# A change to a kernel

A Trainium2 kernel in raw Bass. Each change is traced through the code before it is run; then its result is given, and at the end why.

## The inputs

From the reference program:

~~~python
kernel_name = 'mk_decoder_preln_d2_seqx_r8_c05b1f'
~~~

The reference program's inputs, by name, type and shape:

~~~text
x: float32 [4, 256, 256]
ctx_512: float32 [4, 256, 64]
L0_attn_log_decay: float32 [16]
L0_attn_Wq: float32 [256, 256]
L0_attn_Wk: float32 [256, 256]
L0_attn_Wv: float32 [256, 256]
L0_attn_Wo: float32 [256, 256]
L0_attn_Wg1: float32 [256, 16]
L0_attn_Wg2: float32 [16, 256]
L0_attn_norm_w: float32 [256]
L0_xattn_W: float32 [1, 128]
L0_xattn_b: float32 [1]
L0_ffn_gate_w: float32 [16, 256]
L0_ffn_w1: float32 [16, 352, 256]
L0_ffn_w2: float32 [16, 256, 176]
L0_ffn_shared_w1: float32 [704, 256]
L0_ffn_shared_w2: float32 [256, 352]
L1_attn_wq: float32 [256, 256]
L1_attn_wk: float32 [256, 256]
L1_attn_wv: float32 [256, 256]
L1_attn_wo: float32 [256, 256]
L1_xattn_Wq: float32 [2048, 256]
L1_xattn_w_kc_q: float32 [16, 128, 192]
L1_xattn_w_kc_kv: float32 [16, 128, 64]
L1_xattn_W_qr: float32 [16, 192, 64]
L1_xattn_W_kr: float32 [16, 64, 64]
L1_xattn_Wo: float32 [256, 2048]
L1_ffn_gate_w: float32 [16, 256]
L1_ffn_w13: float32 [16, 352, 256]
L1_ffn_w2: float32 [16, 256, 176]
L1_ffn_sw13: float32 [704, 256]
L1_ffn_sw2: float32 [256, 352]
~~~

## The kernel

This version passes the check below. Parts that the changes do not touch are left out, as marked.

~~~python
from contextlib import ExitStack
import numpy as np
import concourse.bass as bass
from concourse import mybir
F32 = mybir.dt.float32
F32R = mybir.dt.float32r
BF16 = mybir.dt.bfloat16
ALU = mybir.AluOpType
ACT = mybir.ActivationFunctionType
AX = mybir.AxisListType.X
P = 128
D = 256
NB, SEQ = 4, 256
TILES = NB * SEQ // P
KD = D // P
HEADS, HD = 16, 16
# ... lines 17 to 29 left out
def pack_layout():
    at, n = {}, 0
    for name, width in (("wq", 4 * D), ("kcq", 4 * XQ), ("qrT", 2 * 4 * LO), ("krT", 4 * XC), ("kckv", 4 * XC), ("woT", 4 * D)):
# ... lines 33 to 36 left out
def cx_layout():
    at, n = {}, 0
    for name, width in (("cosq", 3 * 2 * SEQ), ("sinq", 3 * 2 * SEQ), ("coskv", SEQ), ("sinkv", SEQ)):
        at[name] = (n, n + width)
        n += width
    return at, n
CX, CX_W = cx_layout()
def const_layout():
# ... lines 45 to 51 stand in the diff
CONST, CONST_W = const_layout()
CONST_FIRST = CONST["odd"][1]
def build(nc, d, out):
    with ExitStack() as ctx:
        def sb(name, shape, dt=F32, c=ctx):
            return c.enter_context(nc.sbuf_tensor(name, shape, dt))
        def sem(name):
            return ctx.enter_context(nc.semaphore(name))
        ps = ctx.enter_context(nc.psum_tensor("ps", [P, 8, 512], F32))
        X = sb("X", [P, TILES, D])
        xn = sb("xn", [P, TILES, D])
# ... lines 63 to 71 left out
        def k(name):
            a, b = CONST[name]
            return cst[:, a:b]
        ident = k("ident")
        neg_qs = k("neg_qs")
        a_ctx = ctx.enter_context(ExitStack())
        wqkv0 = sb("wqkv0", [P, 3, KD, D])
        wg1 = sb("wg1", [P, KD, HD])
        wg2 = sb("wg2", [HD, KD, 128])
        wo = sb("wo", [P, 2, KD, D])
        normw = sb("normw", [P, KD])
# ... lines 83 to 90 stand in the diff
            kE = sb("kE", [P, NB, 2, SEQ], c=phase)
            kO = sb("kO", [P, NB, 2, SEQ], c=phase)
# ... lines 93 to 99 stand in the diff
                DT = sb("DT", [P, HEADS, SEQ], c=layer0)
                g1S = sb("g1S", [HD, NB, SEQ], c=layer0)
                sgate = sb("sgate", [P, NB, 512], c=layer0)
                sq = sb("sq", [P, 512], c=layer0)
                rms = sb("rms", [P, 512], c=layer0)
                xb_c = sb("xb_c", [64, NB, SEQ], c=layer0)
                xb_w = sb("xb_w", [64, 129], c=layer0)
                xb_a = sb("xb_a", [P, TILES], c=layer0)
                xsig = sb("xsig", [P, TILES, SEQ], c=layer0)
                rrec = sb("rrec", [P, 2, SEQ], c=layer0)
            with ExitStack() as layer1:
# ... lines 111 to 113 left out
                prec_r = sb("prec_r", [P, 32, HD], c=layer1)
                Q = sb("Q", [P, 3, 2, 512], c=layer1)
        phase = ExitStack()
        with phase:
            xTh = sb("xTh", [P, KD, 2, HALF], F32R, c=phase)
            xTl = sb("xTl", [P, KD, 2, HALF], F32R, c=phase)
# ... lines 120 to 128 left out
            expert_rows = sb("expert_rows", [64, 128], F32R, c=phase)
# ... lines 130 to 142 left out
        with phase:
# ... lines 144 to 157 left out
            probs_q = sb("probs_q", [P, 2, 2, 2, 2, SEQ], c=phase)
            probs_t = sb("probs_t", [P, 2, 2, 512], c=phase)
            contexts_sb = sb("contexts_sb", [P, 2, SEQ], c=phase)
            with ExitStack() as weights:
                wx = sb("wx", [P, 2, XPACK], c=weights)
            kvh = sb("kvh", [P, NB, SEQ], F32R, c=phase)
            kvl = sb("kvl", [P, NB, SEQ], F32R, c=phase)
            tSl = sb("tSl", [P, 2, SEQ], F32R, c=phase)
# ... lines 166 to 168 left out
        x_loaded = [sem(f"x_loaded{b}") for b in range(NB)]
        first_const, const_loaded = sem("first_const"), sem("const_loaded")
        wq_loaded, wkv_loaded, wg_loaded, wo_loaded, w1_loaded, xb_loaded, xb_b_loaded = map(
            sem, ("wq_loaded", "wkv_loaded", "wg_loaded", "wo_loaded", "w1_loaded", "xb_loaded", "xb_b_loaded"))
        x_done, x_part = sem("x_done"), sem("x_part")
        norm_stats, norm_var, norm_ln, norm_rstd, norm_done = map(sem, ("norm_stats", "norm_var", "norm_ln", "norm_rstd", "norm_done"))
        eps_ready = sem("eps_ready")
        setup_v = sem("setup_v")
        dt_exp = sem("dt_exp")
        dt_ready = sem("dt_ready")
# ... lines 179 to 185 stand in the diff
            sem, ("pe_o", "og_ready", "sq_ready", "pe_ss", "rms_ready", "rec_ready", "on_ready", "pe_out"))
        pe_xb, pe_xa, xa_ready, xsig_ready, xsig_scaled, xb_part = map(sem, ("pe_xb", "pe_xa", "xa_ready", "xsig_ready", "xsig_scaled", "xb_part"))
        out_done = sem("out_done")
        wx_in = [sem(f"wx_in{u}") for u in range(2)]
        cx_in, kvc_in = sem("cx_in"), sem("kvc_in")
        (x_zeroed, kv_products, kv_rotated, pe_kv_tokens, kv_tokens_copied, pe_merged_q, merged_q_copied, pe_merged_s, merged_s_copied, pe_merged_o, merged_o_copied, pe_latent, rope_products, latent_rotated, pe_operand, operand_hi, pe_xscores, xmax_done,
         probs_scaled, pe_probs_t, probs_t_by_vector, probs_t_by_scalar, operand_lo, kv_hi, kv_lo, xprobs_done, pe_contexts, sums_inverted, contexts_copied, pe_xout) = map(sem, (
            "x_zeroed", "kv_products", "kv_rotated", "pe_kv_tokens", "kv_tokens_copied", "pe_merged_q", "merged_q_copied", "pe_merged_s", "merged_s_copied", "pe_merged_o", "merged_o_copied", "pe_latent", "rope_products", "latent_rotated", "pe_operand",
            "operand_hi", "pe_xscores", "xmax_done", "probs_scaled", "pe_probs_t", "probs_t_by_vector", "probs_t_by_scalar", "operand_lo", "kv_hi", "kv_lo", "xprobs_done", "pe_contexts", "sums_inverted", "contexts_copied", "pe_xout"))
        ld_loaded = sem("ld_loaded")
        pad_ready = sem("pad_ready")
        pe_ffn_xt, xt_hi, xt_lo, pe_logits, logits_copied, pe_logits_tok, logits_shifted, logits_exp, router_steps, pe_combine_t, combine_hi, combine_lo = map(
            sem, ("pe_ffn_xt", "xt_hi", "xt_lo", "pe_logits", "logits_copied", "pe_logits_tok", "logits_shifted", "logits_exp", "router_steps", "pe_combine_t", "combine_hi", "combine_lo"))
        router_w_in = sem("router_w_in")
        ffn_filled, expert_rows_ready, pe_row_shares, row_shares_copied = map(sem, ("ffn_filled", "expert_rows_ready", "pe_row_shares", "row_shares_copied"))
        raw_in = [[sem(f"raw_in{l}_{u}") for u in range(RING)] for l in range(2)]
        w_hi, w_lo = [[sem(f"{n}{l}") for l in range(2)] for n in ("w_hi", "w_lo")]
        pe_gate_part, pe_up_part, silu_done, gated, weighted, act_hi, act_lo, pe_down = [
            [sem(f"{n}{l}") for l in range(2)] for n in ("pe_gate_part", "pe_up_part", "silu_done", "gated", "weighted", "act_hi", "act_lo", "pe_down")]
        y_copied, pe_y_tokens = sem("y_copied"), sem("pe_y_tokens")
# ... lines 206 to 208 left out
        HALVES = 2 * NB
        STEPS = 3 * HALVES
        def step_scores(n):
            return ps[:, 4 + 2 * (n % 2):6 + 2 * (n % 2), :]
        def by_group(tile, b, half, m):
            return tile[:, b % 2, 8 * half:8 * half + 8, :].rearrange("p (i m e) q -> p i m e q", i=2, m=2)[:, :, m]
# ... lines 215 to 220 stand in the diff
        def value_columns(t):
            return vpad[:, t, :].rearrange("p (h c) -> p h c", h=HEADS)[:, :, 0:HD]
        def value_weights(t, m, g, e):
            at = 64 * (4 * m + g) + HD * e
            return vpad[:, t, at:at + 32]
# ... lines 226 to 231 left out
        def xscore_bank(ab):
            return 3 + ab
        def turned_bank(ab):
            return 5 + ab
        CONTEXT_BANK = 5
        def half_chunk(last, u):
            return (u % RING, u // RING) if last else (u // 2, u % 2)
        def y_bank(t):
            return (7, 0, 5, 4)[t // 2]
        def blocks(eng):
            yield 0, False
            with eng.Fori(1, CHUNKS // RING - 1) as i:
                yield i, False
            yield CHUNKS // RING - 1, True
        @block.sync
        def _(sp):
            xf = d["x"].rearrange("b n d -> (b n) d").rearrange("(t p) d -> p t d", p=P)
# ... lines 249 to 265 left out
            sp.dma_start(wqkv1[:, :, :, :], d["wqkv1"]).then_inc(w1_loaded, 16)
# ... lines 267 to 296 left out
        def _(v):
# ... lines 298 to 314 left out
            def normalise(n, b):
                v.wait_ge(norm_rstd, norm_seq(n, b) + 1)
                for t in (2 * b, 2 * b + 1):
                    v.tensor_scalar(xn[:, t, :], X[:, t, :], mv[:, t, 0:1], rstd[:, t:t + 1],
                                    ALU.subtract, ALU.mult).then_inc(norm_done, 1)
# ... lines 320 to 331 stand in the diff
            def spread_reciprocals(b):
                v.wait_ge(rec_ready, NB + b + 1)
                if b >= 1:
                    v.wait_ge(pe_ss, NB + b)
                v.tensor_copy(prec_r[:, :, :], prec_q[:, :].unsqueeze(2).to_broadcast([P, 32, HD])).then_inc(spread_ready, 1)
            def scaled(l, b):
                if b >= 1:
                    v.wait_ge(pe_out, NB * l + b)
                if l == 0:
# ... lines 341 to 343 left out
                    for m in range(2):
                        v.scalar_tensor_tensor(on[:, m, :], og[:, b % 2, m, :], normw[:, m:m + 1], rrec[:, m, :], ALU.mult, ALU.mult).then_inc(on_ready, 1)
                else:
                    v.wait_ge(pe_ss, NB + b + 1)
                    v.wait_ge(og_ready, NB + b + 1)
                    v.tensor_tensor(flat(on[:, :, :]), flat(og[:, b % 2]), ps[:, RECIPROCAL_BANK, :], ALU.mult).then_inc(on_ready, 2)
            def add_out(l, b):
                v.wait_ge(pe_out, NB * l + b + 1)
                for t in range(2):
                    v.tensor_tensor(X[:, 2 * b + t, :], X[:, 2 * b + t, :], ps[:, out_bank(l, b), 256 * t:256 * t + 256], ALU.add).then_inc(
                        x_done if l else x_part, 1)
            def bilinear(b):
                for t in (2 * b, 2 * b + 1):
                    v.wait_ge(xb_part, t + 1)
                    v.wait_ge(norm_done, 2 * norm_seq(1, b) + t % 2 + 1)
                    v.scalar_tensor_tensor(X[:, t, :], xn[:, t, :], 1.0 - 0.6, xsig[:, t, :], ALU.mult, ALU.add).then_inc(x_done, 2)
            def decayed(n):
                v.wait_ge(pe_s, n + 1)
                b, half, k = n // 6, n // 3 % 2, n % 3
                if k == 0:
                    v.tensor_tensor(P1[:, b % 2, 8 * half:8 * half + 8, :], step_scores(n).rearrange("p i (h q) -> p (i h) q", h=4),
                                    DT[:, 8 * half:8 * half + 8, 0:128], ALU.mult).then_inc(p_done, 1)
                else:
                    v.tensor_tensor(by_group(P0, b, half, k - 1), step_scores(n).rearrange("p i (e q) -> p i e q", e=2),
                                    DT[:, 8 * half:8 * half + 8, :].rearrange("p (i m e) q -> p i m e q", i=2, m=2)[:, :, k - 1], ALU.mult).then_inc(p_done, 1)
            def row_max(n):
                v.wait_ge(pe_s, STEPS + n + 1)
# ... lines 371 to 373 left out
            def copy_transposed(n):
                v.wait_ge(pe_ta, n + 1)
                b, half, k = n // 6, n // 3 % 2, n % 3
                if k == 0:
                    v.tensor_copy(P0[:, b % 2, 8 * half:8 * half + 4, 0:128], ps[:, 2, :].rearrange("p (h q) -> p h q", h=4)).then_inc(ta_copied, 1)
                else:
                    v.tensor_copy(by_group(P0, b, half, k - 1)[:, :, :, 128:256], ps[:, 2, :].rearrange("p (i e q) -> p i e q", i=2, e=2)).then_inc(ta_copied, 1)
            def attention0():
                for turn in range(HALVES + 4):
# ... lines 383 to 385 left out
                    for k in range(3):
# ... lines 387 to 392 left out
                        if n == 3:
                            v.wait_ge(const_loaded, 16)
                            v.tensor_copy(identb[:, :], ident).then_inc(setup_v, 1)
# ... lines 396 to 404 left out
                        if at == (1, 1) and 0 <= b < NB:
                            v.wait_ge(pe_o, b + 1)
                            v.wait_ge(gate_ready, b + 1)
                            v.scalar_tensor_tensor(flat(og[:, b % 2]), sgate[:, b, :], 1.0, ps[:, value_bank(0, b), :], ALU.add, ALU.mult).then_inc(og_ready, 1)
# ... lines 409 to 438 left out
            def experts(l):
# ... lines 440 to 447 left out
                for i, last in blocks(v):
                    for u in range(2 * RING):
# ... lines 450 to 454 left out
                        else:
# ... lines 456 to 458 left out
                            v.tensor_tensor(shared_gate[:, u % 2, :], silu_g[:, u % 2, :], row_shares[:, hf, :], ALU.mult).then_inc(gated[l], 1)
                            v.wait_ge(gated[l], n + 1 - SHARED_N)
                        v.wait_ge(pe_up_part[l], n + 1)
                        v.tensor_tensor(weighted_h[:, u % 2, :], ps[:, 5 + u % 2, :], gate[:, u % 2, :], ALU.mult).then_inc(weighted[l], 1)
# ... lines 463 to 482 left out
            def add_experts(l, hf):
                for t in range(4 * hf, 4 * hf + 4):
                    v.wait_ge(pe_y_tokens, 4 * l + t // 2 + 1)
                    v.tensor_tensor(X[:, t, :], X[:, t, :], ps[:, y_bank(t), 256 * (t % 2):256 * (t % 2) + 256], ALU.add).then_inc(x_done, 1)
                    if l == 0 and t % 2:
                        norm_statistics(3, t // 2)
            def router_maxima(l):
# ... lines 490 to 494 left out
                v.tensor_tensor(logits_s[:, :, :].rearrange("p (q h) e -> p q h e", h=2), lg, by_tile.unsqueeze(3).to_broadcast([P, 4, 2, E]), ALU.add).then_inc(logits_shifted, 1)
            def router_probabilities(l):
                base = ROUTER_STEPS * l
                v.wait_ge(logits_exp, l + 1)
                v.tensor_reduce(softmax_den[:, 0, :], exp_logits[:, :, :], AX, ALU.add).then_inc(router_steps, 1)
# ... lines 500 to 503 left out
                v.tensor_tensor(prob[:, :, 0:E], exp_logits[:, :, :], softmax_den[:, 1, :].unsqueeze(2).to_broadcast([P, TILES, E]), ALU.mult).then_inc(router_steps, 1)
                v.wait_ge(router_steps, base + 5)
            def router_choice(l):
# ... lines 507 to 517 left out
                if l == 1:
                    v.tensor_reduce(softmax_den[:, 0, :], comb[:, :, 0:E], AX, ALU.add).then_inc(router_steps, 1)
                    v.wait_ge(router_steps, base + 24)
                    v.tensor_scalar(softmax_den[:, 0, :], softmax_den[:, 0, :], 1e-20, None, ALU.add).then_inc(router_steps, 1)
# ... lines 522 to 524 left out
                    v.tensor_tensor(comb[:, :, 0:E], comb[:, :, 0:E], softmax_den[:, 1, :].unsqueeze(2).to_broadcast([P, TILES, E]), ALU.mult).then_inc(router_steps, 1)
# ... lines 526 to 528 left out
            def cross():
                v.wait_ge(x_done, 8 * 4)
                def rope(w, j):
# ... lines 532 to 535 left out
                    v.tensor_tensor(r1[:, j, :], ps[:, n % 2, :], kx("cosq")[:, 512 * TILE_ORDER[j]:512 * TILE_ORDER[j] + 512], ALU.mult).then_inc(rope_products, 1)
                    v.tensor_tensor(r2[:, j, :], ps[:, n % 2, :], kx("sinq")[:, 512 * TILE_ORDER[j]:512 * TILE_ORDER[j] + 512], ALU.mult).then_inc(rope_products, 1)
                gm = k("gmask").rearrange("p (j e) -> p j e", j=3)
                for hg in range(GROUPS):
                    if hg == 2:
                        v.wait_ge(kvc_in, 32)
                        for j, tab in enumerate(("coskv", "sinkv")):
                            v.tensor_tensor(kvc[:, j, :, :], kvc[:, j, :, :], kx(tab).unsqueeze(1).to_broadcast([P, NB, SEQ]), ALU.mult).then_inc(kv_products, 1)
                        v.wait_ge(kv_products, 2)
                        v.tensor_tensor(kvT[:, :, :], kvc[:, 0, :, :], kvc[:, 1, :, :], ALU.add).then_inc(kv_rotated, 1)
# ... lines 546 to 550 left out
                    for part in range(2):
                        v.wait_ge(pe_merged_s, 2 * hg + part + 1)
                        for piece, j, e in ((0, 0, 0), (0, 0, 1), (1, 1, 0), (2, 1, 1), (3, 2, 0), (3, 2, 1)):
                            col = XC * ((j + e) % 2)
                            v.tensor_scalar(merged_s[:, hg, part, piece, col:col + XC], ps[:, 4 + part, 128 * j + XC * e:128 * j + XC * e + XC],
                                            gm[:, j, e:e + 1], None, ALU.mult).then_inc(merged_s_copied, 1)
# ... lines 557 to 578 left out
                def add_output(b):
                    v.wait_ge(pe_xout, GROUPS * (b + 1))
                    for t in range(2):
                        v.tensor_tensor(X[:, 2 * b + t, :], X[:, 2 * b + t, :], ps[:, 7, 256 * t:256 * t + 256], ALU.add).then_inc(x_done, 1)
# ... lines 583 to 616 left out
            v.tensor_scalar(xb_a[:, :], ps[:, XA_BANK, 0:TILES], xb_b[:, 0:1], 0.5, ALU.add, ALU.mult).then_inc(xa_ready, 1)
# ... lines 618 to 625 left out
        def _(a):
            def norm(n, b):
# ... lines 628 to 632 left out
                a.activation(rstd[:, 2 * b:2 * b + 2], lnvar[:, 2 * b:2 * b + 2], ACT.Exp, scale=-0.5).then_inc(norm_rstd, 1)
            def decay(heads):
                for h in heads:
                    a.activation(DT[:, 4 * (h // 2 % 4) + 2 * (h // 8) + h % 2, :], k("dist"), ACT.Exp, scale=ld_bc[:, h:h + 1]).then_inc(dt_exp, 1)
            def transposed_tokens(i, b):
                a.wait_ge(pe_xt, i + 1)
                a.activation(xT4[:, :, b, :], ps[:, 7 if i >= NB else PIECE_BANK["x"], :].rearrange("p (k s) -> p k s", k=KD), ACT.Copy).then_inc(xt_ready, 1)
            def attention0():
# ... lines 641 to 654 left out
                a.preload_act_table_set(LN_EXP)
                norm(0, 2)
                norm(0, 3)
                decay(range(4, 8))
                decay(range(12, 16))
# ... lines 660 to 666 stand in the diff
                        norm(2, b - 2)
                    if c < NB:
                        queries(c)
                        keys(c)
                        if period == 0:
# ... lines 672 to 678 stand in the diff
                        values(c)
                    if 0 <= b < NB:
                        a.wait_ge(og_ready, b + 1)
                        a.activation(sq[:, :], og[:, b % 2].rearrange("p m s -> p (m s)"), ACT.Square).then_inc(sq_ready, 1)
                    if c < NB:
# ... lines 684 to 688 left out
            def root(b):
                a.wait_ge(pe_ss, b + 1)
                a.activation(rms[:, :], ps[:, value_bank(0, b), :], ACT.Ln, bias=eps4[:, 0:1], scale=1.0 / HD).then_inc(rms_ready, 1)
                a.wait_ge(rms_ready, b + 1)
                a.activation(rrec[:, :, :].rearrange("p m s -> p (m s)"), rms[:, :], ACT.Exp, scale=-0.5).then_inc(rec_ready, 1)
            def queries(b):
                a.wait_ge(pe_q, b + 1)
                a.activation(qT[:, b].rearrange("p m s -> p (m s)"), ps[:, PIECE_BANK["q"], :], ACT.Silu).then_inc(q_ready, 1)
            def keys(b):
                a.wait_ge(pe_k, b + 1)
                a.activation(kE[:, b].rearrange("p m s -> p (m s)"), ps[:, PIECE_BANK["k"], :], ACT.Silu, scale=k("even")).then_inc(k_ready, 1)
                a.activation(kO[:, b].rearrange("p m s -> p (m s)"), ps[:, PIECE_BANK["k"], :], ACT.Silu, scale=k("odd")).then_inc(k_ready, 1)
            def values(b):
                a.wait_ge(pe_v, b + 1)
                if b == 0:
                    a.wait_ge(pad_ready, 1)
                for st in range(2):
                    a.activation(value_columns(2 * b + st), ps[:, PIECE_BANK["v"], 256 * st:256 * st + 256].rearrange("p (h e) -> p h e", h=HEADS), ACT.Silu).then_inc(v_ready, 1)
            def gate_inner(b):
                a.wait_ge(pe_g1, b + 1)
                a.activation(g1S[:, b, :], ps[0:HD, PIECE_BANK["g1"], 0:SEQ], ACT.Copy).then_inc(g1_ready, 1)
            def gate(b):
                a.wait_ge(pe_gate, b + 1)
                a.activation(sgate[:, b, :], ps[:, PIECE_BANK["gate"], :], ACT.Tanh, scale=0.5).then_inc(gate_ready, 1)
            def links(pair):
                a.wait_ge(pe_xb, pair + 1)
                a.wait_ge(xa_ready, 1)
                for t in range(4):
                    b = 2 * pair + t // 2
                    a.activation(xsig[:, 2 * b + t % 2, :], ps[:, XB_BANK[pair], 256 * (b % 2):256 * (b % 2) + 256], ACT.Tanh,
                                 scale=0.5, bias=xb_a[:, 2 * b + t % 2:2 * b + t % 2 + 1]).then_inc(xsig_ready, 1)
            def attention1():
                transposed_tokens(NB, 0)
                norm(3, 2)
                for b in range(NB):
                    if b + 1 < NB:
                        transposed_tokens(NB + b + 1, b + 1)
                    if b == 0:
                        norm(3, 3)
                    if b == 0:
                        a.wait_ge(pad_ready, 2)
                    a.wait_ge(pe_v, NB + b + 1)
# ... lines 731 to 736 stand in the diff
                        if 2 <= n < STEPS + 2:
# ... lines 738 to 743 stand in the diff
                            a.activation(og[:, b % 2].rearrange("p m s -> p (m s)"), ps[:, value_bank(1, b), :], ACT.Copy).then_inc(og_ready, 1)
                        if (turn, k) == (HALVES, 1):
                            norm(4, 0)
                            norm(4, 1)
# ... lines 748 to 753 stand in the diff
                if n % 6 == 0 and b >= 2:
                    a.wait_ge(rec_ready, NB + b - 1)
                heads, width = (4, 128) if k == 0 else (2, 256)
                for i in range(2):
                    for h in range(heads):
                        m, e = divmod(h, 2) if k == 0 else (k - 1, h)
                        at = (0 if k == 0 else 16) + 8 * m + 2 * (2 * half + i) + e
# ... lines 761 to 763 left out
            def copy_transposed(n):
                a.wait_ge(pe_tb, n + 1)
                b, half, k = n // 6, n // 3 % 2, n % 3
                if k == 0:
                    a.activation(P0[:, b % 2, 8 * half + 4:8 * half + 8, 0:128], ps[:, 3, :].rearrange("p (h q) -> p h q", h=4), ACT.Copy).then_inc(tb_copied, 1)
                else:
                    a.activation(by_group(P1, b, half, k - 1), ps[:, 3, :].rearrange("p (i e q) -> p i e q", i=2, e=2), ACT.Copy).then_inc(tb_copied, 1)
            def split_hi(l, c, slot, turn):
                a.wait_ge(raw_in[l][slot], 16 * (turn + 1))
                a.activation(whi[:, slot, :], raw[:, slot, :], ACT.Copy).then_inc(w_hi[l], 1)
            def experts(l):
                for kk in range(KD):
                    for hf in range(2):
                        n = 2 * kk + hf
                        a.wait_ge(pe_ffn_xt, 4 * l + n + 1)
                        a.activation(xTh[:, kk, hf, :], ps[:, n, :], ACT.Copy).then_inc(xt_hi, 1)
                split_hi(l, 0, 0, 0)
                a.wait_ge(pe_logits, l + 1)
                a.activation(logits_t[:, :], ps[:, 6, 0:SEQ], ACT.Copy).then_inc(logits_copied, 1)
                split_hi(l, 1, 1, 0)
                a.activation(expert_rows[:, :], k("expert_rows")[0:64, :], ACT.Copy).then_inc(expert_rows_ready, 1)
                a.wait_ge(logits_shifted, l + 1)
                a.activation(exp_logits[:, :, :], logits_s[:, :, :], ACT.Exp).then_inc(logits_exp, 1)
                for i, last in blocks(a):
                    for u in range(2 * RING):
# ... lines 789 to 793 left out
                        a.activation(h_hi[:, u % 2, :], weighted_h[:, u % 2, :], ACT.Copy).then_inc(act_hi[l], 1)
                        if isinstance(n, int) and 2 <= n < 4:
                            a.wait_ge(pe_combine_t, 2 * l + n - 1)
                            a.wait_ge(ffn_filled, l + 1)
                            a.activation(shares[0:E, n - 2, :], ps[0:E, 7, :], ACT.Copy).then_inc(combine_hi, 1)
                        if isinstance(n, int) and 4 <= n < 6:
                            a.wait_ge(pe_row_shares, 2 * l + n - 3)
                            a.activation(row_shares[:, n - 4, :], ps[:, 7, :], ACT.Copy).then_inc(row_shares_copied, 1)
# ... lines 802 to 810 left out
            def copy_experts(l, hf):
                a.wait_ge(pe_down[l], 2 * CHUNKS - RING * (1 - hf))
                for mt in range(2):
                    a.activation(y_sb[:, mt, hf, :], ps[:, 2 * mt + hf, :], ACT.Copy).then_inc(y_copied, 1)
            def cross():
                a.wait_ge(x_done, 8 * 4)
                for hg in range(GROUPS):
                    for jj in range(4):
                        a.wait_ge(pe_merged_q, 4 * hg + jj + 1)
                        a.activation(merged_q[:, hg, :, :, LO * jj:LO * jj + LO], ps[:, jj, 0:2 * XQ].rearrange("p (k h f) -> p k h f", k=KD, h=2),
                                     ACT.Copy).then_inc(merged_q_copied, 1)
                    a.wait_ge(pe_merged_o, hg + 1)
                    a.activation(merged_o[:, hg, :, :].rearrange("p e n -> p (e n)"), ps[:, 6, :], ACT.Copy).then_inc(merged_o_copied, 1)
                    a.wait_ge(pe_xt, 8 + hg + 1)
                    a.activation(xT4[:, :, hg, :], ps[:, 7, :].rearrange("p (k s) -> p k s", k=KD), ACT.Copy).then_inc(xt_ready, 1)
                a.wait_ge(kv_rotated, 1)
                a.activation(kvh[:, :, :], kvT[:, :, :], ACT.Copy).then_inc(kv_hi, 1)
# ... lines 828 to 836 left out
                def copy_transposed(w, lt):
                    a.wait_ge(pe_probs_t, 4 * w + 2 * lt + 1)
                    a.activation(probs_t[:, 0, lt, :], ps[:, turned_bank(0), :], ACT.Copy).then_inc(probs_t_by_scalar, 1)
                def contexts(w):
                    a.wait_ge(pe_contexts, w + 1)
                    a.activation(contexts_sb[:, :, :].rearrange("p e s -> p (e s)"), ps[:, CONTEXT_BANK, :], ACT.Copy).then_inc(contexts_copied, 1)
                for w in range(UNITS):
                    a.wait_ge(pe_operand, w + 1)
                    a.activation(tSh[:, :, :].rearrange("p e s -> p (e s)"), ps[:, 2, :], ACT.Copy).then_inc(operand_hi, 1)
# ... lines 846 to 865 left out
        def _(g):
# ... lines 867 to 869 left out
            for part in range(2):
                g.wait_ge(dt_exp, HEADS // 2 * (part + 1))
                diagonal = DT[:, 8 * part:8 * part + 8, 0:128]
                g.tensor_tensor(diagonal, diagonal, k("causal").unsqueeze(1).to_broadcast([P, 8, 128]), ALU.mult).then_inc(dt_ready, 1)
            g.wait_ge(xsig_ready, TILES)
            g.tensor_scalar(xsig[:, :, :], xsig[:, :, :], 0.3, 0.3, ALU.mult, ALU.add).then_inc(xsig_scaled, 1)
            g.wait_ge(xsig_scaled, 1)
            for t in range(TILES):
                g.wait_ge(x_part, t + 1)
                g.tensor_tensor(xsig[:, t, :], xsig[:, t, :], X[:, t, :], ALU.add).then_inc(xb_part, 1)
            def zero_fill(l):
                g.wait_ge(x_done, 8 * (2 + 3 * l))
                g.memset(shares[:, :, :].bitcast(F32), 0.0).then_inc(ffn_filled, 1)
            zero_fill(0)
# ... lines 884 to 898 stand in the diff
            for w in range(NB * GROUPS):
                for j in range(3):
                    g.wait_ge(rope_products, 6 * w + 2 * j + 2)
                    if w >= 1:
                        g.wait_ge(pe_operand, w)
                    for part in range(2):
                        g.tensor_tensor(latent_rot[:, TILE_ORDER[j], part, :], r1[:, j, 256 * part:256 * part + 256], r2[:, j, 256 - 256 * part:512 - 256 * part],
                                        ALU.add).then_inc(latent_rotated, 1)
            zero_fill(1)
        @block.tensor
        def _(pe):
            def mm(o, l, r, start, stop):
                return pe.matmul(o, l, r, start=start, stop=stop, skip_group_check=True)
            def transposed_tokens(l, b):
# ... lines 913 to 917 left out
                for kk in range(KD):
                    for t in range(2):
                        last = pe.transpose(ps[:, bank, 256 * kk + 128 * t:256 * kk + 128 * t + 128], xn[:, 2 * b + t, 128 * kk:128 * kk + 128], ident)
                last.then_inc(pe_xt, 1)
            def features(l, bank, j, b):
                w = (wqkv0, wqkv1)[l]
                for m in range(2):
                    for kk in range(KD):
                        last = mm(ps[:, bank, 256 * m:256 * m + 256], w[:, j, kk, 128 * m:128 * m + 128], xT4[:, kk, b, :], kk == 0, kk == KD - 1)
                return last
            def tokens(l, bank, j, b):
                w = (wqkv0, wqkv1)[l]
                for st in range(2):
                    for kk in range(KD):
                        last = mm(ps[:, bank, 256 * st:256 * st + 256], xT4[:, kk, b, 128 * st:128 * st + 128], w[:, j, kk, :], kk == 0, kk == KD - 1)
                return last
# ... lines 934 to 939 left out
            def gate_inner(b):
                pe.wait_ge(k_ready, 2 * b + 2)
# ... lines 942 to 944 left out
            def queries(b):
# ... lines 946 to 948 left out
                features(0, PIECE_BANK["q"], 0, b).then_inc(pe_q, 1)
            def keys(b):
                features(0, PIECE_BANK["k"], 1, b).then_inc(pe_k, 1)
            def values(b):
                pe.wait_ge(q_ready, b + 1)
                tokens(0, PIECE_BANK["v"], 2, b).then_inc(pe_v, 1)
# ... lines 955 to 961 left out
            def mixed_values(b, quarter):
# ... lines 963 to 970 left out
                for e in range(2):
                    for g in range(4):
                        last = mm(ps[32 * g:32 * g + 32, value_bank(0, b), 256 * m + 128 * st:256 * m + 256], value_weights(2 * b + st, m, g, e),
                                  (P0 if st == 0 else P1)[:, b % 2, 4 * g + 2 * m + e, :], st + m + e == 0, st + e == 2)
# ... lines 975 to 982 left out
            def scores_by_key(n):
                b, half, k = n // 6, n // 3 % 2, n % 3
# ... lines 985 to 988 left out
                for h in range(heads):
                    m, e = divmod(h, 2) if k == 0 else (k - 1, h)
                    kk = (kE, kO)[e]
                    for i in range(2):
                        r = slice(64 * half + 32 * i, 64 * half + 32 * i + 32)
                        if k == 0:
                            last = mm(by_head[:, i, h, :], kk[r, b, m, 128:256], qT[r, b, m, 128:256], True, True)
# ... lines 996 to 1001 stand in the diff
                    pe.wait_ge(p_done, STEPS + n - 1)
                heads = 4 if k == 0 else 2
                by_head = step_scores(n).rearrange("p i (h s) -> p i h s", h=heads)
                for i in range(2):
                    mm(by_head[:, i] if k == 0 else by_head[:, i, :, 128:256], identb[:, :], negqs[:, :].unsqueeze(1).to_broadcast([P, heads, 128]), True, False)
                for h in range(heads):
                    m, e = divmod(h, 2) if k == 0 else (k - 1, h)
                    kk = (kE, kO)[e]
                    for i in range(2):
                        r = slice(64 * half + 32 * i, 64 * half + 32 * i + 32)
                        if k == 0:
                            last = mm(by_head[:, i, h, :], qT[r, b, m, 0:128], kk[r, b, m, 0:128], False, True)
                        else:
                            last = mm(by_head[:, i, h, :], qT[r, b, m, 128:256], kk[r, b, m, :], False, True)
                last.then_inc(pe_s, 1)
            def transposed_probabilities(n):
                k = n % 3
                pe.wait_ge(p_done, STEPS + n + 1)
                for bank, done, copied in ((2, pe_ta, ta_copied), (3, pe_tb, tb_copied)):
# ... lines 1021 to 1028 left out
                    last.then_inc(done, 1)
# ... lines 1030 to 1052 left out
            def attention0():
# ... lines 1054 to 1068 left out
                for turn in range(HALVES + 4):
                    b, c = turn // 2 - 1, turn // 2 + 1
                    for k_ in range(3):
                        n, at = 3 * turn + k_, (turn % 2, k_)
                        if n < STEPS:
                            if n % 6 == 0:
                                pe.wait_ge(q_ready, turn // 2 + 1)
                                pe.wait_ge(k_ready, 2 * (turn // 2) + 2)
# ... lines 1077 to 1109 left out
            def attention1():
                pe.wait_ge(w1_loaded, 16)
                transposed_tokens(1, 0)
                y_tokens(0, 1)
                for b in range(NB):
                    if b + 1 < NB:
                        transposed_tokens(1, b + 1)
# ... lines 1117 to 1127 stand in the diff
                        n = 3 * turn + k
                        if n < STEPS:
                            if n % 6 == 0:
                                pe.wait_ge(q_ready, NB + turn // 2 + 1)
                                pe.wait_ge(k_ready, 2 * (NB + turn // 2) + 2)
# ... lines 1133 to 1145 stand in the diff
                            mixed_probabilities(b, 0)
                        if turn % 2 and 0 <= b < NB:
                            mixed_probabilities(b, k + 1)
                        if (turn % 2, k) == (1, 2) and 0 <= b < NB:
                            reciprocals_by_feature(b)
                        if (turn % 2, k) == (0, 2) and 1 <= b <= NB:
                            output(1, b - 1)
            def experts(l):
                stage = 2 + 3 * l
                for kk in range(KD):
                    for hf in range(2):
                        for t in range(4):
                            pe.wait_ge(norm_done, 2 * norm_seq(stage, 2 * hf + t // 2) + t % 2 + 1)
                            last = pe.transpose(ps[:, 2 * kk + hf, 128 * t:128 * t + 128], xn[:, 4 * hf + t, 128 * kk:128 * kk + 128], ident)
# ... lines 1160 to 1162 left out
                for kk in range(KD):
                    for x in (xTh, xTl):
                        for q in range(4):
                            last = mm(ps[32 * q:32 * q + 32, 6, 0:SEQ], router_w[:, kk, :], x[:, kk, q // 2, 256 * (q % 2):256 * (q % 2) + 256].bitcast(F32),
# ... lines 1167 to 1198 left out
                def shares_by_row(hf):
# ... lines 1200 to 1204 left out
                    mm(ps[:, 7, :], expert_rows[:, :], shares[:, hf, :], True, True).then_inc(pe_row_shares, 1)
# ... lines 1206 to 1240 left out
            def cross():
# ... lines 1242 to 1253 left out
                for hg in range(GROUPS):
                    slot = hg % 2
                    pe.wait_ge(wx_in[slot], 16 * (hg // 2 + 1))
                    wq = part_of(slot, "wq").rearrange("p (h d) -> p h d", h=4)
# ... lines 1258 to 1301 left out
                def query_side(w):
# ... lines 1303 to 1306 left out
                    for part in range(2):
                        for pair in range(2):
                            half = slice(64 * (1 - pair), 64 * (1 - pair) + 64)
# ... lines 1310 to 1394 left out
def constants():
    c = np.zeros((P, CONST_W), np.float32)
    p = np.arange(P)
    def put(name, a):
        lo, hi = CONST[name]
        c[:, lo:hi] = np.asarray(a, np.float32).reshape(P, hi - lo)
    put("ident", np.eye(P))
    q = np.arange(SEQ)
    put("dist", np.maximum(q[None] - p[:, None], 0))
    put("causal", p[None] >= p[:, None])
    put("neg_qs", np.where(p[None] > p[:, None], NEG, 0.0))
    head = (np.arange(3)[None] * P + p[:, None]) // LO
    put("gmask", head[:, :, None] == np.arange(3)[None, :, None] + np.arange(2)[None, None, :])
    put("even", (p // HD) % 2 == 0)
    put("odd", (p // HD) % 2 == 1)
    scale = 1.0 / HD ** 0.5
# ... lines 1411 to 1421 stand in the diff
def cross_constants():
    c = np.zeros((P, CX_W), np.float32)
    p = np.arange(P)
    pos = np.arange(SEQ, dtype=np.float32)
    def put(name, a):
        lo, hi = CX[name]
        c[:, lo:hi] = np.asarray(a, np.float32).reshape(P, hi - lo)
    def angles(dim, feature):
        inv = np.float32(1.0) / np.float32(10000.0) ** (np.arange(0, dim, 2, dtype=np.float32) / np.float32(dim))
        return (pos * inv[feature // 2][..., None]).astype(np.float32)
    f = (np.arange(3)[None] * P + p[:, None]) % LO
    lo, hi = angles(XQ, f), angles(XQ, f + LO)
    put("cosq", np.stack([np.cos(lo), np.cos(hi)], axis=2))
    put("sinq", np.stack([np.sin(hi), -np.sin(lo)], axis=2))
    g = angles(XC, p % XC)
    put("coskv", np.cos(g))
    put("sinkv", np.where((p % XC < XC // 2)[:, None], -1.0, 1.0) * np.sin(g))
    return c
def cross_pack(i):
    o = np.zeros((GROUPS, P, XPACK), np.float32)
    def put(name, a):
        lo, hi = XP[name]
        o[:, 0:a.shape[1], lo:hi] = a.reshape(GROUPS, a.shape[1], hi - lo)
# ... lines 1445 to 1450 left out
    put("kckv", by_group(i["L1_xattn_w_kc_kv"], 0, 2, 1, 3))
    put("woT", by_group(i["L1_xattn_Wo"].T.reshape(XH, XK, D), 0, 2, 1, 3))
    return o
def rows_to_lhs(w):
    return w.reshape(KD, P, -1).transpose(1, 0, 2)
def router_columns(w):
    o = np.zeros((P, KD, 32), np.float32)
    o[:, :, :E] = rows_to_lhs(w.T)
    return o
def expert_pack(w13, w2, s13, s2):
    def rows(experts, shared):
        o = np.zeros((CHUNKS, P, D), np.float32)
        o[:SHARED_CHUNKS].reshape(-1, D)[:SHARED] = shared
        o[SHARED_CHUNKS:] = experts.reshape(E, -1, PER_EXPERT, D).transpose(1, 0, 2, 3).reshape(-1, P, D)
        return o
    g = rows(w13[:, :INNER], s13[:SHARED]).reshape(CHUNKS, P, KD, P)
    u = rows(w13[:, INNER:], s13[SHARED:]).reshape(CHUNKS, P, KD, P)
    dn = rows(w2.transpose(0, 2, 1), s2.T)
    g = g.transpose(0, 3, 2, 1).reshape(CHUNKS, P, 2 * P)
    u = u.transpose(0, 3, 2, 1).reshape(CHUNKS, P, 2 * P)
    return np.concatenate([g, u, dn], axis=2)
def lay_out(i):
# ... lines 1473 to 1479 stand in the diff
        "x": i["x"],
        "const": constants(),
        "ld": np.broadcast_to(i["L0_attn_log_decay"], (P, HEADS)),
        "wqkv0": np.stack([rows_to_lhs(i[f"L0_attn_W{c}"]) for c in "qkv"], axis=1),
        "wg1": rows_to_lhs(i["L0_attn_Wg1"]),
        "wg2": i["L0_attn_Wg2"].reshape(HD, KD, P),
        "wo": np.stack([rows_to_lhs(i["L0_attn_Wo"]), rows_to_lhs(i["L1_attn_wo"].T)], axis=1),
        "normw": i["L0_attn_norm_w"].reshape(KD, P).T,
# ... lines 1488 to 1494 stand in the diff
        "cx": cross_constants(),
        "kvc": np.stack([np.concatenate([ctxT, ctxT]), np.concatenate([ctxT[turn], ctxT[turn]])], axis=1),
        "ffn0": expert_pack(i["L0_ffn_w1"], i["L0_ffn_w2"], i["L0_ffn_shared_w1"], i["L0_ffn_shared_w2"]),
        "ffn1": expert_pack(i["L1_ffn_w13"], i["L1_ffn_w2"], i["L1_ffn_sw13"], i["L1_ffn_sw2"]),
    }
def kernel(**inputs):
# ... lines 1501 to 1510 left out
    out = nc.dram_tensor("out", (NB, SEQ, D), F32, kind="ExternalOutput").ap()
# ... lines 1512 to 1514 left out
~~~

## The check

Each version is built for the chip and then run in the instruction-level simulator with its race detector on. The run must end, and the outputs must be finite and agree with the reference within bounds. A version can fail by a data race, a semaphore race, a deadlock, NaN or inf, wrong values, a read of memory that it has not written, or a refusal by the build. The simulator fills memory that was never written with NaN and refuses most reads of bytes that still belong to an earlier tile. The race detector takes semaphore waits and drains, with what follows from them, as order. Queue order serves between TensorE's matmuls and transposes, except in the row-tile case below; on another engine it does not order a compute instruction's write after an earlier compute instruction's read, whatever the distance. It also counts as data races, when nothing orders them, two engines on one PSUM bank and 32-partition quadrant, reads included; two matmuls from different row tiles of one tiling mode into one bank and quadrant; and two Pool instructions in which different Q7 cores both read or both write the same 16 partitions, the cores being counted from each operand's start partition. A wait on an engine's compute instruction covers its earlier compute instructions. Most reads of SBUF or PSUM bytes last written under another tensor's name are refused, padding included.

## Change 1, to the kernel above

~~~diff
--- before.py
+++ after.py
@@ -45,7 +45,7 @@
     at, n = {}, 0
     for name, width in (("ident", 128), ("dist", SEQ), ("causal", 128), ("even", 1), ("odd", 1), ("neg_qs", 128),
                         ("gmask", 6), ("even_s", 1), ("odd_s", 1), ("block_ones", 128),
-                        ("cos", SEQ), ("sin", SEQ), ("expert_rows", 128)):
+                        ("cos", 2 * HD), ("sin", 2 * HD), ("expert_rows", 128)):
         at[name] = (n, n + width)
         n += width
     return at, n
@@ -83,8 +83,7 @@
         ld_bc = sb("ld_bc", [P, HEADS])
         xT4 = sb("xT4", [P, KD, NB, SEQ])
         xb_b = sb("xb_b", [P, 1])
-        kT = sb("kT", [P, 2, SEQ])
-        wqkv1 = sb("wqkv1", [P, 5, KD, D])
+        wqkv1 = sb("wqkv1", [P, 3, KD, D])
         phase = ExitStack()
         with phase:
             qT = sb("qT", [P, NB, 2, SEQ], c=phase)
@@ -93,7 +92,7 @@
             vpad = sb("vpad", [P, TILES, 32 * HEADS], c=phase)
             P0 = sb("P0", [P, 2, HEADS, 256], c=phase)
             P1 = sb("P1", [P, 2, HEADS, 128], c=phase)
-            sg = P0[:, 1, 0:8, :].rearrange("p (j a) q -> p j (a q)", j=4)
+            sg = P0[:, 1, :, :].rearrange("p (n j a) q -> p n j (a q)", n=2, j=4)
             og = sb("og", [P, 2, 2, SEQ], c=phase)
             on = sb("on", [P, 2, SEQ], c=phase)
             with ExitStack() as layer0:
@@ -179,7 +178,7 @@
         pe_xt, xt_ready, pe_q, pe_k, pe_v, pe_g1, pe_gate, pe_f = map(sem, ("pe_xt", "xt_ready", "pe_q", "pe_k", "pe_v", "pe_g1", "pe_gate", "pe_f"))
         g1_ready, gate_ready, q_ready, k_ready, v_ready = map(sem, ("g1_ready", "gate_ready", "q_ready", "k_ready", "v_ready"))
         spread_ready = sem("spread_ready")
-        rope_done, k_sum = map(sem, ("rope_done", "k_sum"))
+        rope_done, q_sum, k_sum, pe_turn = map(sem, ("rope_done", "q_sum", "k_sum", "pe_turn"))
         pe_s, p_done, max_done, pe_ta, ta_copied, pe_tb, tb_copied = map(
             sem, ("pe_s", "p_done", "max_done", "pe_ta", "ta_copied", "pe_tb", "tb_copied"))
         pe_o, og_ready, sq_ready, pe_ss, rms_ready, rec_ready, on_ready, pe_out = map(
@@ -215,6 +214,8 @@
         def value_bank(l, b):
             return 0 if l else 1
         RECIPROCAL_BANK = 1
+        def rope_bank(b, j):
+            return 4 * ((b + 1) % 2) + j
         PIECE_BANK = dict(x=2, q=0, k=2, v=0, g1=2, gate=0)
         XB_BANK = (1, 3)
         XA_BANK = 7
@@ -320,12 +321,16 @@
             def flat(x):
                 return x.rearrange("p m s -> p (m s)")
             def project1(b):
-                for j, tab in enumerate(("cos", "sin", "cos", "sin")):
-                    v.wait_ge(pe_f, 4 * b + j + 1)
-                    if b >= 1:
-                        v.wait_ge(q_ready if j < 2 else k_sum, 4 + b if j < 2 else b)
-                    v.tensor_tensor(sg[:, j, :].rearrange("p (m s) -> p m s", m=2), ps[:, j, :].rearrange("p (m s) -> p m s", m=2),
-                                    k(tab).unsqueeze(1).to_broadcast([P, 2, SEQ]), ALU.mult).then_inc(rope_done, 1)
+                for j in range(2):
+                    v.wait_ge(pe_f, 2 * b + j + 1)
+                    if b >= 2:
+                        v.wait_ge(pe_turn, 2 * (b - 2) + j + 1)
+                    x = ps[:, rope_bank(b, j), :].rearrange("p (t h c) -> p t h c", t=2, h=HEADS)
+                    along, across = (sg[:, b % 2, 2 * j + n, :].rearrange("p (t h c) -> p t h c", t=2, h=HEADS) for n in range(2))
+                    cos, sin = (k(tab).rearrange("p (t c) -> p t c", t=2).unsqueeze(2) for tab in ("cos", "sin"))
+                    v.tensor_tensor(along, x, cos.to_broadcast([P, 2, HEADS, HD]), ALU.mult).then_inc(rope_done, 1)
+                    for e in range(2):
+                        v.tensor_tensor(across[:, :, :, e::2], x[:, :, :, 1 - e::2], sin[:, :, :, e::2].to_broadcast([P, 2, HEADS, HD // 2]), ALU.mult).then_inc(rope_done, 1)
             def reciprocals(b):
                 v.wait_ge(p_done, STEPS + 6 * b + 6)
                 v.reciprocal(prec_q[:, :], psum_q[:, b % 2, :]).then_inc(rec_ready, 1)
@@ -660,7 +665,7 @@
                 for period in range(NB + 3):
                     b, c = period - 1, period + 1
                     if 1 <= b <= NB:
-                        if c < NB:
+                        if c <= NB:
                             a.preload_act_table_set(LN_EXP)
                         root(b - 1)
                     if b >= 2:
@@ -672,7 +677,7 @@
                             links(0)
                         gate_inner(c)
                     if 1 <= b <= NB:
-                        if c <= NB:
+                        if c < NB:
                             a.preload_act_table_set(LN_EXP)
                         norm(1, b - 1)
                     if c < NB:
@@ -731,6 +736,8 @@
                     for st in range(2):
                         a.activation(value_columns(2 * b + st), ps[:, 6, 256 * st:256 * st + 256].rearrange("p (h e) -> p h e", h=HEADS),
                                      ACT.Copy).then_inc(v_ready, 1)
+                    if b >= 1:
+                        turned(b - 1)
                 for turn in range(HALVES + 4):
                     for k in range(3):
                         n = 3 * turn + k
@@ -738,6 +745,8 @@
                             copy_transposed(n - 2)
                         if n < STEPS:
                             probabilities(n)
+                        if n == 1:
+                            turned(NB - 1)
                         b = turn // 2 - 2
                         if (turn % 2, k) == (0, 0) and 0 <= b < NB:
                             a.wait_ge(pe_o, NB + b + 1)
@@ -748,6 +757,12 @@
                         if (turn, k) == (HALVES + 1, 1):
                             norm(4, 2)
                 norm(4, NB - 1)
+            def turned(b):
+                a.wait_ge(pe_turn, 2 * b + 1)
+                a.activation(qT[:, b].rearrange("p m s -> p (m s)"), ps[:, 2, :], ACT.Copy).then_inc(q_ready, 1)
+                a.wait_ge(pe_turn, 2 * b + 2)
+                for half, sign in ((kE, "even_s"), (kO, "odd_s")):
+                    a.activation(half[:, b].rearrange("p m s -> p (m s)"), ps[:, 3, :], ACT.Identity, scale=k(sign)).then_inc(k_ready, 1)
             def probabilities(n):
                 b, half, k = n // 6, n // 3 % 2, n % 3
                 a.wait_ge(max_done, n + 1)
@@ -884,15 +899,9 @@
             g.wait_ge(pe_down[0], 2 * CHUNKS)
             g.memset(vpad[:, :, :], 0.0).then_inc(pad_ready, 1)
             for b in range(NB):
-                g.wait_ge(rope_done, 4 * b + 2)
-                g.tensor_tensor(qT[:, b].rearrange("p m s -> p (m s)"), sg[:, 0, :], sg[:, 1, :], ALU.add).then_inc(q_ready, 1)
-                g.wait_ge(rope_done, 4 * b + 4)
-                if b >= 1:
-                    g.wait_ge(k_ready, 2 * (NB + b))
-                g.tensor_tensor(kT[:, :, :].rearrange("p m s -> p (m s)"), sg[:, 2, :], sg[:, 3, :], ALU.add).then_inc(k_sum, 1)
-                g.wait_ge(k_sum, b + 1)
-                g.tensor_scalar(kE[:, b], kT[:, :, :], k("even_s"), None, ALU.mult).then_inc(k_ready, 1)
-                g.tensor_scalar(kO[:, b], kT[:, :, :], k("odd_s"), None, ALU.mult).then_inc(k_ready, 1)
+                for j, done in enumerate((q_sum, k_sum)):
+                    g.wait_ge(rope_done, 6 * b + 3 * j + 3)
+                    g.tensor_tensor(sg[:, b % 2, 2 * j, :], sg[:, b % 2, 2 * j, :], sg[:, b % 2, 2 * j + 1, :], ALU.add).then_inc(done, 1)
             g.wait_ge(x_done, 8 * 4)
             for hg in range(GROUPS):
                 g.memset(merged_s[:, hg, :, :, :], 0.0).then_inc(x_zeroed, 1)
@@ -996,6 +1005,17 @@
                         else:
                             last = mm(by_head[:, i, h, :], kk[r, b, m, 0:128], qT[r, b, m, :], True, True)
                 last.then_inc(pe_s, 1)
+            def turned(b):
+                for j, summed in enumerate((q_sum, k_sum)):
+                    pe.wait_ge(summed, b + 1)
+                    if b >= 1 and j == 0:
+                        pe.wait_ge(q_ready, NB + b)
+                    if b >= 1 and j == 1:
+                        pe.wait_ge(k_ready, 2 * (NB + b))
+                    for m in range(2):
+                        for t in range(2):
+                            last = pe.transpose(ps[:, 2 + j, 256 * m + 128 * t:256 * m + 128 * t + 128], sg[:, b % 2, 2 * j, 256 * t + 128 * m:256 * t + 128 * m + 128], ident)
+                    last.then_inc(pe_turn, 1)
             def scores_by_query(n):
                 b, half, k = n // 6, n // 3 % 2, n % 3
                 if n >= 2:
@@ -1117,11 +1137,13 @@
                     pe.wait_ge(xt_ready, NB + b + 1)
                     if b >= 1:
                         pe.wait_ge(v_ready, 2 * (NB + b))
-                    tokens(1, 6, 4, b).then_inc(pe_v, 1)
-                    for j in range(4):
-                        if b >= 1:
-                            pe.wait_ge(rope_done, 4 * (b - 1) + j + 1)
-                        features(1, j, j, b).then_inc(pe_f, 1)
+                    tokens(1, 6, 2, b).then_inc(pe_v, 1)
+                    for j in range(2):
+                        if b >= 2:
+                            pe.wait_ge(rope_done, 6 * (b - 2) + 3 * j + 3)
+                        tokens(1, rope_bank(b, j), j, b).then_inc(pe_f, 1)
+                    if b >= 1:
+                        turned(b - 1)
                 pe.wait_ge(setup_v, 2)
                 for turn in range(HALVES + 4):
                     for k in range(3):
@@ -1133,13 +1155,15 @@
                             if n == 0:
                                 pe.wait_ge(x_done, 8 * 3)
                                 pe.wait_ge(v_ready, 4 * NB)
-                            if n == STEPS // NB:
-                                pe.wait_ge(q_ready, 2 * NB)
-                                pe.wait_ge(k_sum, NB)
+                            if n == 0:
+                                pe.wait_ge(rope_done, 6 * (NB - 1))
                             scores_by_query(n)
+                        if n == 1:
+                            turned(NB - 1)
                         if 2 <= n < STEPS + 2:
                             if n == 2:
-                                pe.wait_ge(rope_done, 4 * NB)
+                                pe.wait_ge(q_ready, 2 * NB)
+                                pe.wait_ge(k_ready, 4 * NB)
                             transposed_probabilities(n - 2)
                         b = turn // 2 - 1
                         if (turn % 2, k) == (0, 2) and 0 <= b < NB:
@@ -1411,11 +1435,12 @@
     put("even_s", ((p // HD) % 2 == 0) * scale)
     put("odd_s", ((p // HD) % 2 == 1) * scale)
     put("block_ones", (p[:, None] // HD) == (p[None] // HD))
-    dd = p % HD
+    dd = np.arange(HD)
     inv = np.float32(10000.0) ** (-(np.arange(0, HD, 2, dtype=np.float32) / np.float32(HD)))
-    ang = (q.astype(np.float32)[None] * inv[dd // 2][:, None]).astype(np.float32)
+    position = (p[:, None] + P * np.arange(2)[None]).astype(np.float32)
+    ang = (position[:, :, None] * inv[dd // 2][None, None]).astype(np.float32)
     put("cos", np.cos(ang))
-    put("sin", np.where(dd[:, None] % 2 == 0, -1.0, 1.0) * np.sin(ang))
+    put("sin", np.where(dd % 2 == 0, -1.0, 1.0) * np.sin(ang))
     r = p[:, None]
     put("expert_rows", (r < 64) & (r % 32 < E) & (p[None] // PER_EXPERT == r % 32))
     return c
@@ -1473,7 +1498,6 @@
     i = {k: np.asarray(v) for k, v in i.items()}
     ctxT = i["ctx_512"].transpose(2, 0, 1)
     xw = i["L0_xattn_W"][0]
-    swap = np.arange(D) ^ 1
     turn = np.arange(XC) ^ (XC // 2)
     wq, wk, wv = (i[f"L1_attn_w{c}"] for c in "qkv")
     return {
@@ -1488,7 +1512,7 @@
         "xb_c": ctxT,
         "xb_w": np.concatenate([np.broadcast_to(xw[64:, None], (64, 128)), xw[:64, None]], axis=1),
         "xb_b": np.broadcast_to(i["L0_xattn_b"].reshape(1, 1), (P, 1)),
-        "wqkv1": np.stack([rows_to_lhs(w.T) for w in (wq, wq[swap], wk, wk[swap], wv)], axis=1),
+        "wqkv1": np.stack([rows_to_lhs(w.T) for w in (wq, wk, wv)], axis=1),
         "gate0": router_columns(i["L0_ffn_gate_w"]),
         "gate1": router_columns(i["L1_ffn_gate_w"]),
         "wx": cross_pack(i),
~~~

### Trace

1. Hunks in order.
- `cos` and `sin` constants narrow to 32 columns each.
- `kT` goes. `wqkv1` shrinks from 5 to 3 blocks.
- `sg` grows to all of `P0[:,1]`, shape [128,2,4,512].
- Semaphores `q_sum` and `pe_turn` are added.
- `rope_bank` gives banks 4,5 for b=0,2 and 0,1 for b=1,3.
- `project1` is rewritten token-major, with 6 `rope_done` per b.
- Two `preload_act_table_set` conditions move.
- ScalarE gains `turned`, which writes qT, kE and kO from banks 2 and 3.
- Pool keeps only two in-place sums per b.
- TensorE gains `turned`, called also at n=1, its projections become `tokens`, and the waits at n=0, 2 and 6 change.
- Host tables and `wqkv1` packing change.

2. Shapes and values. `tokens` puts token 128t+p on partition p, with feature 16h+c in column 256t+16h+c. The cos table holds position p+128t and angle `inv[c//2]` in column 16t+c, so `"p (t c) -> p t c"` matches. For e=0, `across` takes odd x times sin at even c, which is negative: out_even = x0·cos − x1·sin. For e=1 it is x1·cos + x0·sin. The swapped weight rows gave the same. Both e values together fill `across`, so no byte of it stays unwritten. The operands have three free dims, and the page on DVE scalar operands in the Trainium skill describes this instruction as three 3-D patterns. Only one input is in PSUM, so the one-PSUM-tensor rule holds.

3. Transposes. The source `sg[:, b%2, 2*j, 256*t+128*m : +128]` is token by feature. The result lands at column 256m+128t, which is the layout of `qT[:, b]` viewed as (m s). K uses bank 3 and gets its even/odd mask and scale through `scale=k(sign)`, a [P,1] operand as in `keys`. Everything is fp32, and each transpose fills its own 128 columns. The values are right.

4. Counts of `rope_done`. b=0, j=0 gives 3 and j=1 gives 6; b=1 gives 9 and 12; b=3 gives 21 and 24. Pool waits 6b+3j+3, which is 3, 6, ..., 24. TensorE at b=2 waits 3 before bank 4 and 6 before bank 5. At b=3 it waits 9 and 12 before banks 0 and 1. These match the Vector reads of the same banks two trips earlier. `pe_f` ends at 8, and `project1(3)` asks 7 and 8.

5. Could `sg` be overwritten early? `project1(2)` writes half 0 after `pe_turn` 1 (j=0) and 2 (j=1). Those follow the TensorE reads of half 0, which followed `q_sum` and `k_sum`, hence the Pool reads too. `project1(3)` waits 3 and 4. Closed by `v.wait_ge(pe_turn, 2 * (b - 2) + j + 1)`.

6. Banks 2 and 3. TensorE `turned(1)` waits `q_ready` NB+1 and `k_ready` 2(NB+1), and ScalarE gives exactly these in `turned(0)`. `turned(3)` waits `q_ready` 7 and `k_ready` 14. The probability transposes first use banks 2 and 3 after `q_ready` 8 and `k_ready` 16. Before this stage the banks held expert sums read by `copy_experts`. The waits inside `y_tokens` are left out, but it consumes `y_sb`, which those copies make.

7. Start of scores. n=0 writes banks 4,5. `rope_done` 18 covers `project1` through b=2, the last user of 4,5. n=1 writes 6,7, covered by `v_ready` 16 and the earlier `xt_ready`. Banks 0 and 1 are reused by later value and reciprocal work after n=2, whose `k_ready` 16 follows `project1(3)`. P0[:,1] is rewritten from n=6 on, after `turned(3)` read `sg`. Closed.

8. Can it hang? TensorE at b=1 issues `tokens` for b=1 and then waits `q_sum` 1, which needs only `project1(0)`. ScalarE at b=1 copies V and then waits `pe_turn` 1. TensorE at b=2 needs `xt_ready` for b=2, posted by ScalarE at b=1 before its `turned(0)`. For the last batch, scores 0 and 1 are issued before TensorE `turned(3)`, and ScalarE probabilities 0 and 1 need those scores and their maxima (`max_done`), not `turned(3)`. `scores_by_query(2)` asks for probability 0, already available. No cycle appears in the printed lines. The Vector caller of `project1` is left out.

9. Do banks 4 and 5 at b=0 collide with the expert output? `y_bank(t)` for t=4,5 is 5 and for t=6,7 is 4. TensorE runs `y_tokens(0, 1)` into them, then `transposed_tokens(1, 1)`, V into bank 6, and `tokens(1, 4, 0, 0)`. Vector reads banks 5 and 4 in `add_experts(0, 1)`. The old code used banks 0 to 3 here, so this reuse is new. Printed waits for b=0 are `xt_ready` NB+1 and nothing on `x_done`; `x_done` 24 comes only at n=0. That `xt_ready` precedes `norm(3, 2)` on ScalarE, so it does not cover the adds.

10. One possible cover remains: `transposed_tokens(1, 1)` needs xn of b=1, from `normalise(3, 1)` on Vector. If that stands after `add_experts(0, 1)` in the Vector stream, its `norm_done` covers the reads. If it stands before, TensorE writes and Vector reads meet unordered. The Vector order is in left-out lines, and so are the exact waits of `transposed_tokens`. This stays open.

11. Memory reuse. The upper half of P0[:,1] is newly written in `project1(1)`. Expert-phase tensors may share it, but the write follows `pe_f` 3, behind TensorE's last reads of those tensors. All phases start at the same lowered base, so overlap between phases keeps its shape. qT, kE and kO are written by ScalarE behind `pe_turn`, later still. Space only shrinks.

12. Neighbours. The moved preloads affect which table is resident, not values; the back end places a load before an activation that needs one. Pool's removed work took its `q_ready` and `k_ready` increments with it, and ScalarE supplies 1 and 2 per b in their place. The printed waits on `rope_done` were rescaled, and those on `k_sum` removed or replaced. Two more semaphores are small against the 256 on the core, of which some are reserved.

13. Weighing. Arithmetic, counts, the buffer ring and late bank reuse close. The riskiest access is the b=0 write of banks 4 and 5 against `add_experts(0, 1)`. Its only printed candidate is the `norm_done` dependency through `transposed_tokens(1, b + 1)`, whose Vector position is not shown. No printed line proves a conflict, so the forecast leans narrowly to a pass, with a data race on those banks as the main alternative.

Verdict before the run: it passes the check (chance of passing: 57 in 100).

### Result

The version failed with a data race.

~~~text
PsumBankConflict: PSUM bank conflict (core 0): PE WRITE(ps) and the earlier DVE READ(ps) both use PSUM bank 5, partitions 0-31, and nothing orders them: the earlier instruction is DVE instruction #346 and engine PE is only synchronized with DVE instructions through #344.
Prior Instruction I-831 : DVE TensorTensor wait:S[pe_y_tokens]>=3 out=[dt.float32@X_set+1280:[[2048, 128], [1, 256]]] in=[dt.float32@X_set+1280:[[2048, 128], [1, 256]], dt.float32@ps_set+2816:[[4096, 128], [1, 256]]] op=AluOpType.add  update:S[x_done]++1
Current Instruction I-4986 :  PE Matmult out=[dt.float32@ps_set+2560:[[4096, 128], [1, 256]]] in=[dt.float32@wqkv1_set+512:[[1536, 128], [1, 256]], dt.float32@xT4_set:[[2048, 128], [1, 128]]] start_tensor_calc=True stop_tensor_calc=False tile_size=(128, 128) tile_position=(0, 0) 
~~~

## Trying a fix

Steps 9 and 10 found this. PE write `ps_set+2560` is `tokens(1, 5, 1, 0)`. DVE #346 reads `ps_set+2816` into `X_set+1280`, `add_experts(0, 1)` at t=5. PE's coverage ends at #344. The remedy is `x_done` 24 before batch 0 enters either bank.

~~~diff
--- before.py
+++ after.py
@@ -1139,4 +1139,6 @@
                         pe.wait_ge(v_ready, 2 * (NB + b))
                     tokens(1, 6, 2, b).then_inc(pe_v, 1)
+                    if b == 0:
+                        pe.wait_ge(x_done, 8 * 3)
                     for j in range(2):
                         if b >= 2:
~~~

Count 24 follows the add at t=7, so it covers all reads of banks 4 and 5. The main risk is a cycle. The read at t=5 ran before `pe_f` 2 existed, so `add_experts(0, 1)` precedes `project1(0)` on Vector, and V for batch 0 is already issued. Left-out waits in `norm_statistics`, or a later race hidden until now, could still fail it. Chance of passing: 85 in 100.

The patched version passed the check.

The pass confirms that the missing order was the fault; the patched version was not run on a chip. The wait cures it and keeps the change. Bank 4 is written first and needs the add at t=7, so 24 is the exact count. Batch 0's query and key projections can no longer run beside those adds; its V projection stands before the wait and still can. Untested: swapping the parity in `rope_bank`, with this wait at b=1 and the `rope_done` count at n=0 raised to 24.

## Why change 1 failed

The deciding rule, in the check and on the Trainium skill's PSUM page, is that two engines on one bank and quadrant need an order. Before the change, the query and key projections used banks 0 to 3, and `pe.wait_ge(x_done, 8 * 3)` stood before scores first wrote 4 and 5. The page reports `PSUM_COLLISION` and wrong reads where two such accesses overlap in time, so a chip can meet this fault; an early write would also destroy unread sums.

The trace in hindsight. Step 10 left the pair open on a possible cover, "needs xn of b=1", and did not trace its inputs. In the printed `add_experts`, `norm_statistics(3, t // 2)` runs at odd t, so batch 1's statistics come at t=3, in half 0. Nothing printed in that chain needs t=4..7, so the cover would rest on Vector order alone. The message shows that this order does not give it: TensorE is synchronized with Vector only through #344, before the add at t=5.

Step 13 then let a cover that no line showed outweigh a missing wait, and forecast a pass. Step 9's remark that `xt_ready` precedes `norm(3, 2)` pointed to the race. The recounts of `rope_done`, `q_ready` and `k_ready` in steps 4 and 6 hold.

To carry over. When a change moves an early write to other PSUM banks, list each bank's last reader in the preceding stage and find the wait, or the chain of waits, that puts that reader before the first write. A wait whose data comes only from the other half of the tiles does not establish that order by dependency.
